# A change to a kernel

A Trainium2 kernel in raw Bass. Each change is traced through the code before it is run; then its result is given, and at the end why.

## The inputs

From the reference program:

~~~python
kernel_name = 'mk_seq_postln_d1_jaxref_r8_d7ed37'
~~~

The reference program's inputs, by name, type and shape:

~~~text
L0_attn_x: float32 [4, 1024, 128]
L0_attn_W_in: float32 [128, 416]
L0_attn_conv_k: float32 [4, 1, 160]
L0_attn_theta: float32 [1, 1, 32, 4, 8]
L0_attn_decay_slopes: float32 [28]
L0_attn_anchor_slopes: float32 [4]
L0_attn_score_scale: float32 [32]
L0_attn_W_re: float32 [4, 4]
L0_attn_W_im: float32 [4, 4]
L0_attn_norm_scale: float32 [8]
L0_attn_W_out: float32 [128, 128]
L0_ffn_router_w: float32 [8, 128]
L0_ffn_w_fc: float32 [8, 512, 128]
L0_ffn_w_proj: float32 [8, 128, 512]
L0_ffn_shared_fc: float32 [512, 128]
L0_ffn_shared_proj: float32 [128, 512]
~~~

## The kernel

This version passes the check below. Parts that the changes do not touch are left out, as marked.

~~~python
from contextlib import ExitStack
import concourse.bass as bass
from concourse import mybir
ALU = mybir.AluOpType
ACT = mybir.ActivationFunctionType
AX = mybir.AxisListType
F32 = mybir.dt.float32
F32R = mybir.dt.float32r
I32 = mybir.dt.int32
U32 = mybir.dt.uint32
P = 128
D = 128
B, L = 4, 1024
TPB = L // P
NT = B * TPB
K, H, M, KQ = 32, 4, 8, 4
REP = K // KQ
KH = K * H
# ... lines 19 to 21 left out
HALO = TAPS - 1
E, FF = 8, 512
FC = FF // P
NE = E + 1
GT = 4
NG = NT // GT
NTOK = B * L
NINV = 2
ROWS = 256
# ... lines 31 to 36 left out
def build(nc, x, W_in, conv_k, theta, decay_slopes, anchor_slopes, score_scale, W_re, W_im,
          norm_scale, W_out, router_w, w_fc, w_proj, shared_fc, shared_proj, tables, out):
    ctx = ExitStack()
    def sb(name, shape, dt=F32, c=ctx):
        return c.enter_context(nc.sbuf_tensor(name, shape, dt))
    def ps(name, shape, c):
        return c.enter_context(nc.psum_tensor(name, shape, F32))
    with ctx:
        x_tok = sb("x_tok", [P, NT + 1, D])
        xT = sb("xT", [P, 2, B, HALO + L + P], F32R)
        y_all = sb("y_all", [P, NT, KH])
        p_tok = sb("p_tok", [P, TPB, B, K])
        inv_den = sb("inv_den", [P, TPB, B, K])
        ident = sb("ident", [P, P])
        tri = sb("tri", [P, P])
# ... lines 52 to 54 left out
        w_out = sb("w_out", [P, D])
        routerT = sb("routerT", [P, E])
        half_pi = sb("half_pi", [P, 1])
        rows = sb("rows", [P, P + NT])
        x1_dram = nc.dram_tensor("x1_scratch", (NTOK, D), F32, kind="Internal").ap()
        pick_dram = nc.dram_tensor("pick_scratch", (2 * NTOK, D), F32, kind="Internal").ap()
        setup(nc, x, W_in, conv_k, theta, decay_slopes, anchor_slopes, score_scale, W_re, W_im,
# ... lines 62 to 68 stand in the diff
          thblk, w_out, routerT, half_pi, rows):
    with ExitStack() as c:
        def sb(name, shape, dt=F32):
            return c.enter_context(nc.sbuf_tensor("setup_" + name, shape, dt))
        def ps(name, shape):
            return c.enter_context(nc.psum_tensor("setup_" + name, shape, F32))
        def sem(name):
            return c.enter_context(nc.semaphore("setup_" + name))
# ... lines 77 to 122 left out
        x_high = sem("x_high")
        x_low = sem("x_low")
# ... lines 125 to 134 left out
        block = c.enter_context(nc.Block())
        N_SMALL = 7
        @block.sync
        def _(sp_):
            sp_.dma_start(ident[:], tables[:, 0:P]).then_inc(ident_in, 16)
            for b in range(B):
                sp_.dma_start(x_tok[:, b * TPB:(b + 1) * TPB, :],
                              x[b].rearrange("(j p) d -> p j d", p=P)).then_inc(x_in[b], 16)
            sp_.dma_start(tri[:], tables[:, P:2 * P]).then_inc(tabs_in, 16)
            sp_.dma_start(dist[:], tables[:, 2 * P:2 * P + L]).then_inc(tabs_in, 16)
            sp_.dma_start(rows[:], tables[:, 2 * P + L:]).then_inc(tabs_in, 16)
            sp_.wait_ge(tabs_in, 48)
        @block.scalar
        def _(act):
            act.dma_start(w_in[:], W_in).then_inc(w_arrived, 16)
            with nc.allow_non_contiguous_dma(reason="small parameter rows"):
# ... lines 151 to 162 left out
                act.dma_start(w_out[:], W_out).then_inc(small_in, 16)
                act.dma_start(r_w[:], router_w).then_inc(small_in, 16)
            for g in range(2 * B):
                act.wait_ge(x_turned, g + 1)
                b, half = g // 2, g % 2
                nc.scalar.copy(xT[:, 0, b, HALO + half * 512:HALO + (half + 1) * 512], pst[g % 2][:]
                               ).then_inc(x_high, 1)
# ... lines 170 to 177 left out
            nc.scalar.copy(wconv[:, 0], wconv_f[:]).then_inc(made_high, 1)
            act.wait_ge(made, 2)
            nc.scalar.copy(thblk[:, 0], th_f[:]).then_inc(made_high, 1)
# ... lines 181 to 183 left out
            nc.scalar.copy(p_tok[:].rearrange("p j b k -> p (j b k)"), pp[:]).then_inc(p_kept, 1)
            act.wait_ge(made, 3)
            nc.scalar.copy(wq[:, 0], wq_f[:].rearrange("p i q m -> p (i q m)")).then_inc(made_high, 1)
        @block.gpsimd
        def _(pool):
# ... lines 189 to 216 left out
            nc.gpsimd.tensor_tensor(wq_f[:, 1], wq_f[:, 1], wq_t[:, 1], ALU.subtract).then_inc(made, 1)
# ... lines 218 to 224 left out
        def _(pe):
            pe.wait_ge(ident_in, 16)
            def turn(g):
# ... lines 228 to 230 left out
                if g >= 2:
                    pe.wait_ge(x_low, g - 1)
# ... lines 233 to 236 left out
            def scores(b):
                pe.wait_ge(x_low, 2 * b + 2)
# ... lines 239 to 258 left out
            nc.tensor.transpose(pt[:, 0:E], r_w[:], ident[0:E, 0:E]).then_inc(r_turned, 1)
# ... lines 260 to 274 left out
        def _(dve):
# ... lines 276 to 292 left out
            nc.vector.tensor_tensor(ws[:, 1], ws_f[:], ws[:, 0].bitcast(F32), ALU.subtract).then_inc(folded, 1)
# ... lines 294 to 296 left out
            def low(g):
                b, half = g // 2, g % 2
                dve.wait_ge(x_high, g + 1)
                hi = xT[:, 0, b, HALO + half * 512:HALO + (half + 1) * 512]
                nc.vector.tensor_tensor(xT[:, 1, b, HALO + half * 512:HALO + (half + 1) * 512],
                                        pst[g % 2][:], hi.bitcast(F32), ALU.subtract).then_inc(x_low, 1)
# ... lines 303 to 353 left out
            for j in range(1, TPB - 1):
                dve.wait_ge(cum_done, j)
                nc.vector.tensor_tensor(cum[:, j], cum[:, j - 1], pt_v[:, j], ALU.add).then_inc(cum_done, 1)
# ... lines 357 to 361 left out
def memory(nc, xT, y_all, p_tok, inv_den, tri, wconv, wq, thblk, half_pi):
    with ExitStack() as c:
        def sb(name, shape, dt=F32):
            return c.enter_context(nc.sbuf_tensor("memory_" + name, shape, dt))
        def ps(name, shape):
            return c.enter_context(nc.psum_tensor("memory_" + name, shape, F32))
        def sem(name):
            return c.enter_context(nc.semaphore("memory_" + name))
# ... lines 370 to 406 left out
        block = c.enter_context(nc.Block())
# ... lines 408 to 416 left out
        def _(pe):
# ... lines 418 to 465 left out
            def body(step, first, last):
                for b in range(B):
                    if not (last and b + 3 >= B):
                        phases(*ahead(step, b, 3))
                    if not last:
                        values(*ahead(step, b, 4))
                    sums(step, b, first, last)
            steps(pe, front, body)
        @block.scalar
        def _(act):
            def k_part(step, b, lead=False):
# ... lines 477 to 480 left out
                nc.scalar.copy(k_st[:, s, 0, :], pk[:]).then_inc(k_high, 1)
            def rounding(step, b, lead=False):
# ... lines 483 to 490 left out
                nc.scalar.copy(query[:, b, :], pq[:]).then_inc(q_kept, 1)
# ... lines 492 to 503 left out
            def rows(step, b, h, first):
# ... lines 505 to 537 left out
        def _(dve):
# ... lines 539 to 549 left out
            def fraction(step, b, lead=False):
# ... lines 551 to 554 left out
                nc.vector.scalar_tensor_tensor(frac[:, s, :], rounded[:, s, :], -ROUND, ph[:],
                                               ALU.add, ALU.subtract).then_inc(frac_done, 1)
# ... lines 557 to 587 left out
            def body(step, first, last):
                if not first:
                    dve.wait_ge(inverted, 1)
                for b in range(B):
                    if not (last and b + 3 >= B):
                        fraction(*ahead(step, b, 3))
                    if not last:
                        x_part(*ahead(step, b, 4))
                        k_part(*ahead(step, b, 4))
                    read_out(step, b, first)
            steps(dve, front, body)
        @block.gpsimd
        def _(pool):
            def weigh(step, b, lead, first):
# ... lines 602 to 611 left out
                if not first:
                    pool.wait_ge(wfeat_done, i + 1)
                    pool.wait_ge(rows_kept, 2 * (i - B) + 2)
                    nc.gpsimd.sem_inc(carry_due, 1)
                    pool.dma_start(wfeat[0:1, s].rearrange("p h c -> p (h c)"),
                                   last_rows[P - 1:P, b, :], accum_op=ALU.add).then_inc(carried[b], 16)
            for b in range(B):
                weigh(0, b, b < 2, True)
# ... lines 620 to 626 stand in the diff
        w2 = ctx.enter_context(nc.sbuf_tensor("w2", [P, NE, FC, D], F32))
        logits = ctx.enter_context(nc.sbuf_tensor("logits", [P, NT, E], F32))
        weight = ctx.enter_context(nc.sbuf_tensor("weight", [P, 2, NT], F32))
# ... lines 630 to 641 stand in the diff
            return c.enter_context(nc.sbuf_tensor("project_" + name, shape, dt))
        def ps(name, shape):
            return c.enter_context(nc.psum_tensor("project_" + name, shape, F32))
        def sem(name):
            return c.enter_context(nc.semaphore("project_" + name))
        w_nat = sb("w_nat", [P, 2, 2, FC, D])
        sy = sb("sy", [P, GT * KH])
        syT = sb("syT", [P, GT, P])
        res = sb("res", [P, GT, D])
        stats = sb("stats", [P, GT, 6])
        mv = sb("mv", [P, GT, 2])
        std = sb("std", [P, GT])
        rstd = sb("rstd", [P, GT])
# ... lines 655 to 669 stand in the diff
        w_low = sem("w_low")
        silu_done = sem("silu_done")
        sy_ready = sem("sy_ready")
# ... lines 673 to 679 left out
        rstd_done = sem("rstd_done")
        xn_done = sem("xn_done")
        xnT_done = sem("xnT_done")
# ... lines 683 to 696 stand in the diff
            front()
            body(0, 0, 2)
            body(1, 1, 2)
            with eng.Fori(2, NG - 3, 2) as g:
                body(g, 0, 2)
                body(g + 1, 1, 2)
            body(NG - 2, 0, 1)
            body(NG - 1, 1, 0)
        @block.sync
        def _(sp):
# ... lines 707 to 712 left out
            def body(g, s, left):
                if left:
                    sp.wait_ge(turned, 2 * g + 2)
                    load(g + 2, 1 - s, w_fc[bass.ds(g + 1, 1), :, :].rearrange("o f d -> (o f) d"),
                         w_proj[bass.ds(g + 1, 1), :, :].rearrange("o d f -> (o d) f"))
                sp.wait_ge(xn_done, g + 1)
                sp.dma_start(x1_dram[bass.ds(g * (GT * P), GT * P), :].rearrange("(t p) d -> p t d", p=P), xn[:, s]
                             ).then_inc(stored[s], 16)
# ... lines 721 to 724 left out
        def _(pe):
# ... lines 726 to 736 left out
            def turn_y(g):
                pe.wait_ge(sy_ready, g + 1)
                if not (isinstance(g, int) and g == 0):
                    pe.wait_ge(res_done, g)
                for t in range(GT):
                    last = nc.tensor.transpose(pa[:, t * P:(t + 1) * P], sy[:, t * KH:(t + 1) * KH], ident[:])
                last.then_inc(yT_done, 1)
            def proj(g):
                pe.wait_ge(yT_kept, g + 1)
                for t in range(GT):
                    last = nc.tensor.matmul(pa[:, t * D:(t + 1) * D], syT[:, t, :], w_out[:], start=True, stop=True)
# ... lines 748 to 753 stand in the diff
            def route_x(g):
                pe.wait_ge(xnT_kept, g + 1)
                if not (isinstance(g, int) and g == 0):
                    pe.wait_ge(log_kept, g)
# ... lines 758 to 782 stand in the diff
                proj(0)
                turn_y(1)
                turn_x(0, 0)
# ... lines 786 to 793 stand in the diff
                    turn_x(g + 1, 1 - s)
                turn(g + 1, s, 16 * (g - s) + 32 + 32 * s)
                if left > 1:
# ... lines 797 to 803 stand in the diff
            def keep(n, e):
                act.wait_ge(turned, 2 * n + 1)
                nc.scalar.copy(w1[:, 0, bass.ds(e, 1), :].rearrange("p o f -> p (o f)"), pw[0][:]).then_inc(w_kept, 1)
                act.wait_ge(turned, 2 * n + 2)
                nc.scalar.copy(w2[:, bass.ds(e, 1)].rearrange("p o c d -> p (o c d)"), pw[1][:]).then_inc(w_kept, 1)
            def keep_y(g):
                act.wait_ge(yT_done, g + 1)
                nc.scalar.copy(syT[:].rearrange("p t c -> p (t c)"), pa[:]).then_inc(yT_kept, 1)
# ... lines 812 to 831 stand in the diff
            def front():
                silu(0)
                silu(1)
                keep_y(0)
                for n in range(2, NG):
                    silu(n)
# ... lines 838 to 865 stand in the diff
            def low(n, e):
                dve.wait_ge(w_kept, 2 * n + 1)
                nc.vector.tensor_tensor(w1[:, 1, bass.ds(e, 1), :].rearrange("p o f -> p (o f)"), pw[0][:],
                                        w1[:, 0, bass.ds(e, 1), :].rearrange("p o f -> p (o f)").bitcast(F32),
                                        ALU.subtract).then_inc(w_low, 1)
            def take_y(g, first):
                if first:
                    dve.wait_ge(silu_done, 1)
                else:
                    dve.wait_ge(silu_done, 2 if isinstance(g, int) and g == 1 else NG)
# ... lines 876 to 878 left out
            def measure(g, first):
# ... lines 880 to 890 left out
                nc.vector.sem_inc(stats_due, 1)
# ... lines 892 to 895 left out
                dve.wait_ge(std_done, g + 1)
                nc.vector.reciprocal(rstd[:], std[:]).then_inc(rstd_done, 1)
            def normalise(g, s):
# ... lines 899 to 915 stand in the diff
                nc.vector.tensor_copy(logits[:, bass.ds(g * GT, GT), :].rearrange("p t e -> p (t e)"), pl[:]
                                      ).then_inc(log_kept, 1)
            def front():
                take_y(0, True)
                take_y(1, False)
                measure(0, True)
# ... lines 922 to 928 stand in the diff
                keep_logits(0)
            def body(g, s, left):
# ... lines 931 to 937 stand in the diff
                if left:
# ... lines 939 to 947 stand in the diff
def route(nc, logits, tri, rows, weight, take, put, expert):
    TP = 8
    TURNS = 2 * NT // TP
    COLS = SLOTS + SLOTS % 2
    MOST = NTOK // ROWS
    with ExitStack() as c:
        def sb(name, shape, dt=F32):
            return c.enter_context(nc.sbuf_tensor("route_" + name, shape, dt))
        def ps(name, shape):
            return c.enter_context(nc.psum_tensor("route_" + name, shape, F32))
        def sem(name):
            return c.enter_context(nc.semaphore("route_" + name))
# ... lines 960 to 996 left out
        block = c.enter_context(nc.Block())
# ... lines 998 to 1006 left out
        def _(act):
            act.wait_ge(shifted, 1)
            nc.scalar.activation(prob[:], tmp[:], ACT.Exp).then_inc(exp_done, 1)
        @block.tensor
        def _(pe):
# ... lines 1012 to 1015 left out
            def body(n, s, first, last):
                pe.wait_ge(hotA, n + 1)
                pe.wait_ge(hotB, n + 1)
                for u in range(TP):
                    end = nc.tensor.matmul(plist[:], oneA[:, s, u, :], oneB[:, s, u, :], start=(first and u == 0),
                                           stop=(last and u == TP - 1))
                end.then_inc(listed, 1)
# ... lines 1023 to 1030 left out
        def _(pool):
            vv = val[:].rearrange("p r i -> p (r i)")
            def body(n, s, first):
                pool.wait_ge(hotH, n + 1)
                if not first:
                    pool.wait_ge(listed, n - 1)
                nc.gpsimd.tensor_tensor(oneB[:, s], oneH[:, s],
                                        vv[:, bass.ds(n * TP, TP)].unsqueeze(2).broadcast_to([P, TP, COLS]), ALU.mult
                                        ).then_inc(hotB, 1)
            pool.wait_ge(valued, 1)
            turns(pool, body)
        @block.vector
        def _(dve):
# ... lines 1044 to 1058 left out
            nc.vector.tensor_tensor(tmp[:], logits[:], over_e(mx[:, 0]), ALU.subtract).then_inc(shifted, 1)
# ... lines 1060 to 1071 left out
            nc.vector.tensor_tensor(sel[:], oh[:, 0], oh[:, 1], ALU.add).then_inc(sel_done, 1)
# ... lines 1073 to 1107 left out
            def body(n, s, first):
                if not first:
                    dve.wait_ge(listed, n - 1)
                nc.vector.tensor_tensor(oneA[:, s], iota.unsqueeze(1).broadcast_to([P, TP, P]),
                                        lv[:, bass.ds(n * TP, TP)].unsqueeze(2).broadcast_to([P, TP, P]), ALU.is_equal
                                        ).then_inc(hotA, 1)
                if not first:
                    dve.wait_ge(hotB, n - 1)
                nc.vector.tensor_tensor(oneH[:, s], iota[:, 0:COLS].unsqueeze(1).broadcast_to([P, TP, COLS]),
                                        hv[:, bass.ds(n * TP, TP)].unsqueeze(2).broadcast_to([P, TP, COLS]),
                                        ALU.is_equal).then_inc(hotH, 1)
# ... lines 1119 to 1122 left out
            link(nc.vector.tensor_tensor(sl[:, 1], sl[:, 1], sl[:, 0], ALU.max))
            link(nc.vector.tensor_scalar(sl[:, 1], sl[:, 1], -1.0, None, ALU.add))
            nc.vector.tensor_scalar(take[:, 0:SLOTS], sl[:, 1], 0.0, None, ALU.max)
            link(nc.vector.tensor_scalar(sl[:, 2], sl[:, 0], 0.0, float(NTOK), ALU.is_lt, ALU.mult))
# ... lines 1127 to 1135 stand in the diff
        def ps(name, shape):
            return c.enter_context(nc.psum_tensor("routed_" + name, shape, F32))
        def sem(name):
            return c.enter_context(nc.semaphore("routed_" + name))
        take_st = sb("take_st", [P, U, HALVES], U32)
        put_st = sb("put_st", [P, U, HALVES], U32)
        xg = sb("xg", [P, U, HALVES, D])
        xs = sb("xsr", [P, 2, 2, ROWS], F32R)
        w1c = sb("w1c", [P, U, 2, FF], F32R)
        w2c = sb("w2c", [P, U, FC, D])
# ... lines 1146 to 1154 stand in the diff
        scatter_due = sem("scatter_due")
        gathered = [sem(f"gathered{u}") for u in range(U)]
        scattered = [sem(f"scattered{u}") for u in range(U)]
        turned = sem("x_turned_r")
        x_high = sem("x_high_r")
        x_low = sem("x_low_r")
        w_ready = sem("w_ready")
        up_done = sem("up_done_r")
        rel_done = sem("rel_done_r")
# ... lines 1164 to 1180 stand in the diff
            return isinstance(t, int) and t < n
        def passes(t, u):
            return (16 * HALVES // U) * (t - u) + 16 * HALVES
        @block.gpsimd
        def _(pool):
            def gather(t, u):
                pool.wait_ge(take_ready, t + 1)
                if not early(t, U):
                    pool.wait_ge(turned, t - U + 1)
                pool.sem_inc(gather_due, 1)
                for h in range(HALVES):
                    nc.gpsimd.indirect_dma_start(
                        out=xg[:, u, h, :], out_offset=None, in_=x1_dram,
                        in_offset=bass.IndirectOffsetOnAxis(ap=take_st[:, u, h:h + 1], axis=0)
                    ).then_inc(gathered[u], 16)
# ... lines 1196 to 1202 stand in the diff
                pool.wait_ge(put_ready, t + 1)
                pool.sem_inc(scatter_due, 1)
                for h in range(HALVES):
                    nc.gpsimd.indirect_dma_start(
                        out=pick_dram, in_=ob[:, u, h, :], in_offset=None,
                        out_offset=bass.IndirectOffsetOnAxis(ap=put_st[:, u, h:h + 1], axis=0),
                        bounds_check=2 * NTOK - 1, oob_is_err=False).then_inc(scattered[u], 16)
            tiles(pool, front, body)
            for u in range(U):
                pool.wait_ge(scattered[u], 16 * HALVES * len(range(u, TILES, U)))
        @block.tensor
# ... lines 1214 to 1223 stand in the diff
                pe.wait_ge(x_low, t + 1)
                pe.wait_ge(w_ready, t + 1)
                for q in range(FC):
                    if q % 2 == 0 and not early(t, 2):
                        pe.wait_ge(rel_done, 2 * (t - 2) + q // 2 + 1)
                    for m, (a, w) in enumerate(((0, 0), (1, 0), (0, 1))):
                        last = nc.tensor.matmul(ph[s][:, q * ROWS:(q + 1) * ROWS], w1c[:, u, w, q * P:(q + 1) * P],
                                                xs[:, s, a, :], start=(m == 0), stop=(m == 2))
                    if q % 2:
                        last.then_inc(up_done, 1)
# ... lines 1234 to 1257 stand in the diff
            def high(t, u):
# ... lines 1259 to 1265 stand in the diff
                    o = h * 2 * ROWS
                    act.wait_ge(up_done, 2 * t + h + 1)
                    if not early(t, 1):
                        act.wait_ge(hid_done, 2 * t + h - 1)
                    nc.scalar.activation(rel[:, h, :], ph[s][:, o:o + 2 * ROWS], ACT.Relu).then_inc(rel_done, 1)
            def squared(t, u):
                s = u % 2
                for h in range(2):
                    o = h * 2 * ROWS
                    act.wait_ge(rel_done, 2 * t + h + 1)
# ... lines 1276 to 1293 stand in the diff
            def take_part(t, u):
                if not early(t, U):
                    dve.wait_ge(gathered[u], passes(t - U, u))
                nc.vector.tensor_copy(take_st[:, u, :], take[:, bass.ds(t * HALVES, HALVES)]).then_inc(take_ready, 1)
            def put_part(t, u):
                if not early(t, U):
                    dve.wait_ge(scattered[u], passes(t - U, u))
                nc.vector.tensor_copy(put_st[:, u, :], put[:, bass.ds(t * HALVES, HALVES)]).then_inc(put_ready, 1)
            def weights(t, u):
                e = dve.value_load(expert[0:1, bass.ds(t, 1)], min_val=0, max_val=E - 1)
                if not early(t, U):
                    dve.wait_ge(down_done, t - U + 1)
                nc.vector.tensor_copy(w1c[:, u], w1[:, :, bass.ds(e, 1), :].rearrange("p a o f -> p a (o f)").bitcast(F32))
                nc.vector.tensor_copy(w2c[:, u], w2[:, bass.ds(e, 1)].rearrange("p o c d -> p (o c) d")
# ... lines 1308 to 1316 stand in the diff
                for t in range(2):
# ... lines 1318 to 1324 stand in the diff
                    weights(t + 3, (u + 3) % U)
                if not beyond(t, 2):
                    low(t + 2, (u + 2) % U)
# ... lines 1328 to 1336 stand in the diff
        def sb(name, shape, dt=F32):
            return c.enter_context(nc.sbuf_tensor("finish_" + name, shape, dt))
        def sem(name):
            return c.enter_context(nc.semaphore("finish_" + name))
        pick = sb("pick", [P, 2, 2, GT, D])
        one = sb("one", [P, 2, GT, D])
        two = sb("two", [P, 2, GT, D])
        res = sb("resf", [P, 2, GT, D])
# ... lines 1345 to 1365 left out
        block = c.enter_context(nc.Block())
        def groups(eng, front, body):
            front()
            body(0, 0)
            body(1, 1)
            with eng.Fori(2, NG - 3, 2) as g:
                body(g, 0)
                body(g + 1, 1)
            body(NG - 2, 0)
            body(NG - 1, 1)
        def early(g, n):
            return isinstance(g, int) and g < n
        @block.sync
        def _(sp):
# ... lines 1380 to 1387 left out
            def store(g, s):
                sp.wait_ge(xo_done, g + 1)
                sp.wait_ge(xo_part, g + 1)
                sp.dma_start(ov[bass.ds(g * GT, GT)].rearrange("j p d -> p j d"), xo[:, s]).then_inc(stored[s], 16)
# ... lines 1392 to 1403 left out
        def _(pool):
            def body(g, s):
                pool.wait_ge(picked[s], 16 * (g - s) + 32)
                if not early(g, 2):
                    pool.wait_ge(res_done, g - 1)
                wv = weight[:, 0, bass.ds(g * GT, GT)].unsqueeze(2).broadcast_to([P, GT, D])
                nc.gpsimd.tensor_tensor(one[:, s], pick[:, s, 0], wv, ALU.mult).then_inc(one_scaled, 1)
                pool.wait_ge(one_scaled, g + 1)
                nc.gpsimd.tensor_tensor(one[:, s], one[:, s], y_all[:, bass.ds(g * GT, GT), :], ALU.add
                                        ).then_inc(one_done, 1)
            groups(pool, lambda: None, body)
        @block.scalar
        def _(act):
# ... lines 1417 to 1438 left out
            def body(g, s):
                root(g, s)
                if not (isinstance(g, int) and g >= NG - 2):
                    second(g + 2, s)
                normalise(g, s)
            groups(act, front, body)
        @block.vector
        def _(dve):
            nc.vector.memset(eps[:], EPS).then_inc(eps_set, 1)
            def add(g, s):
# ... lines 1449 to 1453 left out
                nc.vector.tensor_tensor(res[:, s], one[:, s], two[:, s], ALU.add).then_inc(res_done, 1)
            def measure(g, s):
# ... lines 1456 to 1460 left out
                nc.vector.sem_inc(stats_done, 1)
# ... lines 1462 to 1464 left out
            def invert(g, s):
# ... lines 1466 to 1473 left out
                nc.vector.tensor_scalar(xo[:, s, t, :], res[:, s, t, :], mv[:, s, t, 0:1], rstd[:, s, t:t + 1],
                                        ALU.subtract, ALU.mult).then_inc(xo_part, 1)
# ... lines 1476 to 1478 left out
            def body(g, s):
                more = not (isinstance(g, int) and g == NG - 1)
                if more:
                    add(g + 1, 1 - s)
                invert(g, s)
                if more:
                    measure(g + 1, 1 - s)
# ... lines 1486 to 1510 left out
~~~

## The check

Each version is built for the chip and then run in the instruction-level simulator with its race detector on. The run must end, and the outputs must be finite and agree with the reference within bounds. A version can fail by a data race, a semaphore race, a deadlock, NaN or inf, wrong values, a read of memory that it has not written, or a refusal by the build. The simulator fills memory that was never written with NaN and refuses most reads of bytes that still belong to an earlier tile.

## Change 1, to the kernel above

~~~diff
--- before.py
+++ after.py
@@ -62,7 +62,8 @@
               norm_scale, W_out, router_w, tables, x_tok, xT, p_tok, inv_den, ident, tri, wconv, wq,
               thblk, w_out, routerT, half_pi, rows)
         memory(nc, xT, y_all, p_tok, inv_den, tri, wconv, wq, thblk, half_pi)
-        mixture(nc, x_tok, y_all, ident, tri, rows, w_out, routerT, w_fc, w_proj, shared_fc, shared_proj,
+        x1T = xT[:].rearrange("p a b l -> p a (b l)")[:, :, 0:NTOK]
+        mixture(nc, x_tok, x1T, y_all, ident, tri, rows, w_out, routerT, w_fc, w_proj, shared_fc, shared_proj,
                 x1_dram, pick_dram, out)
 def setup(nc, x, W_in, conv_k, theta, decay_slopes, anchor_slopes, score_scale, W_re, W_im,
           norm_scale, W_out, router_w, tables, x_tok, xT, p_tok, inv_den, ident, tri, wconv, wq,
@@ -620,7 +621,7 @@
             with pool.Fori(1, TPB) as step:
                 for b in range(B):
                     weigh(step, b, False, False)
-def mixture(nc, x_tok, y_all, ident, tri, rows, w_out, routerT, w_fc, w_proj, shared_fc, shared_proj,
+def mixture(nc, x_tok, x1T, y_all, ident, tri, rows, w_out, routerT, w_fc, w_proj, shared_fc, shared_proj,
             x1_dram, pick_dram, out):
     with ExitStack() as ctx:
         w1 = ctx.enter_context(nc.sbuf_tensor("w1", [P, 2, NE, FF], F32R))
@@ -630,12 +631,12 @@
         take = ctx.enter_context(nc.sbuf_tensor("take", [P, SLOTS + ROWS // P], U32))
         put = ctx.enter_context(nc.sbuf_tensor("put", [P, SLOTS], U32))
         expert = ctx.enter_context(nc.sbuf_tensor("expert", [1, TILES], I32))
-        project(nc, x_tok, y_all, ident, w_out, routerT, w_fc, w_proj, shared_fc, shared_proj, w1, w2,
+        project(nc, x_tok, x1T, y_all, ident, w_out, routerT, w_fc, w_proj, shared_fc, shared_proj, w1, w2,
                 logits, x1_dram)
         route(nc, logits, tri, rows, weight, take, put, expert)
-        routed(nc, ident, w1, w2, take, put, expert, x1_dram, pick_dram)
+        routed(nc, x1T, y_all, ident, w1, w2, take, put, expert, x1_dram, pick_dram)
         finish(nc, y_all, weight, pick_dram, out)
-def project(nc, x_tok, y_all, ident, w_out, routerT, w_fc, w_proj, shared_fc, shared_proj, w1, w2,
+def project(nc, x_tok, x1T, y_all, ident, w_out, routerT, w_fc, w_proj, shared_fc, shared_proj, w1, w2,
             logits, x1_dram):
     with ExitStack() as c:
         def sb(name, shape, dt=F32):
@@ -655,15 +656,10 @@
         eps = sb("eps", [P, 1])
         xn = sb("xn", [P, 2, GT, D])
         xnT = sb("xnT", [P, GT, P])
-        xs = sb("xs", [P, 2, 2, GT * P], F32R)
-        rel = sb("rel", [P, FC, GT * P])
-        hid = sb("hid", [P, FC, GT * P])
         pw = [ps(f"pw{m}", [P, 512]) for m in range(2)]
         pa = ps("pa", [P, 512])
         pb = ps("pb", [P, 512])
         pl = ps("pl", [P, GT * E])
-        phid = [ps(f"phid{i}", [P, GT * P]) for i in range(2)]
-        pout = ps("pout", [P, GT * D])
         w_in = [sem(f"w_in_slot{i}") for i in range(2)]
         turned = sem("w_turned")
         w_kept = sem("w_kept")
@@ -683,14 +679,9 @@
         xnT_kept = sem("xnT_kept")
         xs_high = sem("xs_high")
         xs_done = sem("xs_done")
+        x1_kept = sem("x1_kept")
         log_done = sem("log_done")
         log_kept = sem("log_kept")
-        up_done = sem("up_done")
-        rel_done = sem("rel_done")
-        hid_done = sem("hid_done")
-        hid_act = sem("hid_act")
-        down_done = sem("down_done")
-        acc_done = sem("acc_done")
         stored = [sem(f"stored{i}") for i in range(2)]
         block = c.enter_context(nc.Block())
         def groups(eng, front, body):
@@ -748,6 +739,8 @@
                 last.then_inc(proj_done, 1)
             def turn_x(g, s):
                 pe.wait_ge(xn_done, g + 1)
+                if not (isinstance(g, int) and g == 0):
+                    pe.wait_ge(xs_done, g)
                 for t in range(GT):
                     last = nc.tensor.transpose(pb[:, t * P:(t + 1) * P], xn[:, s, t, :], ident[:])
                 last.then_inc(xnT_done, 1)
@@ -758,25 +751,6 @@
                 for t in range(GT):
                     last = nc.tensor.matmul(pl[:, t * E:(t + 1) * E], xnT[:, t, :], routerT[:], start=True, stop=True)
                 last.then_inc(log_done, 1)
-            def up(g, s, q, first):
-                if q == 0:
-                    pe.wait_ge(xs_done, g + 1)
-                if not (first and q < 2):
-                    pe.wait_ge(rel_done, g * FC + q - 1)
-                for m, (a, w) in enumerate(((0, 0), (1, 0), (0, 1))):
-                    last = nc.tensor.matmul(phid[q % 2][:], w1[:, w, E, q * P:(q + 1) * P], xs[:, s, a, :],
-                                            start=(m == 0), stop=(m == 2))
-                last.then_inc(up_done, 1)
-            def down(g, first):
-                pe.wait_ge(hid_done, (g + 1) * (FC - 1))
-                pe.wait_ge(hid_act, g + 1)
-                if not first:
-                    pe.wait_ge(acc_done, g)
-                for t in range(GT):
-                    for q in range(FC):
-                        last = nc.tensor.matmul(pout[:, t * D:(t + 1) * D], hid[:, q, t * P:(t + 1) * P],
-                                                w2[:, E, q, :], start=(q == 0), stop=(q == FC - 1))
-                last.then_inc(down_done, 1)
             def front():
                 turn(0, 1, 32, True)
                 turn_y(0)
@@ -786,8 +760,6 @@
                 proj(1)
                 route_x(0)
             def body(g, s, left):
-                for q in range(FC):
-                    up(g, s, q, isinstance(g, int) and g == 0)
                 if left > 1:
                     turn_y(g + 2)
                 if left:
@@ -797,7 +769,6 @@
                     proj(g + 2)
                 if left:
                     route_x(g + 1)
-                down(g, isinstance(g, int) and g == 0)
             groups(pe, front, body)
         @block.scalar
         def _(act):
@@ -812,20 +783,13 @@
             def root(g):
                 act.wait_ge(var_done, g + 1)
                 nc.scalar.activation(std[:], mv[:, :, 1], ACT.Sqrt, bias=eps[:]).then_inc(std_done, 1)
-            def keep_x(g, first):
+            def keep_x(g, s):
                 act.wait_ge(xnT_done, g + 1)
-                if not first:
+                if not (isinstance(g, int) and g == 0):
                     act.wait_ge(log_done, g)
-                    act.wait_ge(xs_done, g)
                 nc.scalar.copy(xnT[:].rearrange("p t c -> p (t c)"), pb[:]).then_inc(xnT_kept, 1)
-            def relu(g, q, first):
-                act.wait_ge(up_done, g * FC + q + 1)
-                if q == 0 and not first:
-                    act.wait_ge(down_done, g)
-                nc.scalar.activation(rel[:, q, :], phid[q % 2][:], ACT.Relu).then_inc(rel_done, 1)
-            def square(g):
-                act.wait_ge(rel_done, g * FC + FC)
-                nc.scalar.activation(hid[:, FC - 1, :], rel[:, FC - 1, :], ACT.Square).then_inc(hid_act, 1)
+                nc.scalar.copy(x1T[:, 0, bass.ds(g * (GT * P), GT * P)], pb[:]).then_inc(xs_high, 1)
+                nc.scalar.copy(y_all[:, bass.ds(g * GT, GT), :], xn[:, s]).then_inc(x1_kept, 1)
             def silu(n):
                 v = y_all[:, n * GT:(n + 1) * GT, :]
                 nc.scalar.activation(v, v, ACT.Silu).then_inc(silu_done, 1)
@@ -838,28 +802,17 @@
                 keep(0, E)
                 root(0)
                 keep_y(1)
-                keep_x(0, True)
+                keep_x(0, 0)
                 root(1)
             def body(g, s, left):
-                for q in range(FC):
-                    relu(g, q, isinstance(g, int) and g == 0)
                 if left > 1:
                     keep_y(g + 2)
-                square(g)
                 if left:
-                    keep_x(g + 1, False)
+                    keep_x(g + 1, 1 - s)
                 keep(g + 1, g)
                 if left > 1:
                     root(g + 2)
             groups(act, front, body)
-        @block.gpsimd
-        def _(pool):
-            def body(g, s, left):
-                for q in range(FC - 1):
-                    pool.wait_ge(rel_done, g * FC + q + 1)
-                    nc.gpsimd.tensor_tensor(hid[:, q, :], rel[:, q, :], rel[:, q, :], ALU.mult
-                                            ).then_inc(hid_done, 1)
-            groups(pool, lambda: None, body)
         @block.vector
         def _(dve):
             nc.vector.memset(eps[:], EPS)
@@ -899,17 +852,16 @@
                 dve.wait_ge(rstd_done, g + 1)
                 if not (isinstance(g, int) and g < 2):
                     dve.wait_ge(stored[s], 8 * (g - s))
-                    dve.wait_ge(acc_done, g - 1)
+                    dve.wait_ge(x1_kept, g - 1)
+                    dve.wait_ge(xnT_done, g - 1)
                 for t in range(GT):
                     last = nc.vector.tensor_scalar(xn[:, s, t, :], res[:, t, :], mv[:, t, 0:1], rstd[:, t:t + 1],
                                                    ALU.subtract, ALU.mult)
                 last.then_inc(xn_done, 1)
-            def split(g, s):
-                dve.wait_ge(xnT_kept, g + 1)
-                xv = xnT[:].rearrange("p t c -> p (t c)")
-                nc.vector.tensor_copy(xs[:, s, 0, :], xv).then_inc(xs_high, 1)
+            def low_x(g):
                 dve.wait_ge(xs_high, g + 1)
-                nc.vector.tensor_tensor(xs[:, s, 1, :], xv, xs[:, s, 0, :].bitcast(F32), ALU.subtract
+                cols = bass.ds(g * (GT * P), GT * P)
+                nc.vector.tensor_tensor(x1T[:, 1, cols], pb[:], x1T[:, 0, cols].bitcast(F32), ALU.subtract
                                         ).then_inc(xs_done, 1)
             def keep_logits(g):
                 dve.wait_ge(log_done, g + 1)
@@ -922,7 +874,7 @@
                 low(0, E)
                 invert(0)
                 normalise(0, 0)
-                split(0, 0)
+                low_x(0)
                 measure(1, False)
                 invert(1)
                 normalise(1, 1)
@@ -931,7 +883,7 @@
                 if left > 1:
                     take_y(g + 2, False)
                 if left:
-                    split(g + 1, 1 - s)
+                    low_x(g + 1)
                 low(g + 1, g)
                 if left > 1:
                     measure(g + 2, False)
@@ -939,9 +891,6 @@
                     keep_logits(g + 1)
                 if left > 1:
                     invert(g + 2)
-                dve.wait_ge(down_done, g + 1)
-                nc.vector.tensor_tensor(y_all[:, bass.ds(g * GT, GT), :].rearrange("p t c -> p (t c)"), pout[:],
-                                        xn[:, s].rearrange("p t c -> p (t c)"), ALU.add).then_inc(acc_done, 1)
                 if left > 1:
                     normalise(g + 2, s)
             groups(dve, front, body)
@@ -1127,9 +1076,10 @@
             link(nc.vector.tensor_tensor(sl[:, 1], sl[:, 1], sl[:, 2], ALU.add))
             link(nc.vector.tensor_scalar(sl[:, 2], sl[:, 0], 0.0, float(4 * NTOK), ALU.is_equal, ALU.mult))
             nc.vector.tensor_tensor(put[:], sl[:, 1], sl[:, 2], ALU.add)
-def routed(nc, ident, w1, w2, take, put, expert, x1_dram, pick_dram):
+def routed(nc, x1T, y_all, ident, w1, w2, take, put, expert, x1_dram, pick_dram):
     HALVES = ROWS // P
     U = 4
+    HF = FC // 2
     with ExitStack() as c:
         def sb(name, shape, dt=F32):
             return c.enter_context(nc.sbuf_tensor("routed_" + name, shape, dt))
@@ -1146,9 +1096,13 @@
         rel = sb("relr", [P, 2, 2 * ROWS])
         hid = sb("hidr", [P, 2, FC * ROWS])
         ob = sb("ob", [P, U, HALVES, D])
-        px = [ps(f"px{i}", [P, ROWS]) for i in range(2)]
+        srel = sb("srel", [P, 2, HF * ROWS])
+        shid = sb("shid", [P, FC * ROWS])
+        px = ps("px", [P, ROWS])
         ph = [ps(f"phr{i}", [P, FC * ROWS]) for i in range(2)]
-        po = [ps(f"por{i}", [P, HALVES * D]) for i in range(2)]
+        po = ps("por", [P, HALVES * D])
+        sph = ps("sph", [P, HF * ROWS])
+        spo = ps("spo", [P, HALVES * D])
         take_ready = sem("take_ready")
         put_ready = sem("put_ready")
         gather_due = sem("gather_due")
@@ -1164,17 +1118,24 @@
         hid_done = sem("hid_done_r")
         down_done = sem("down_done_r")
         kept = sem("kept")
+        HEAD = 2
+        s_up_done = sem("s_up_done")
+        s_rel_done = sem("s_rel_done")
+        s_hid_done = sem("s_hid_done")
+        s_down_done = sem("s_down_done")
+        s_added = sem("s_added")
         block = c.enter_context(nc.Block())
         LAST = TILES // U * U if TILES % U else TILES - U
+        assert (LAST - U) * ROWS // 2 == NTOK
         def tiles(eng, front, body):
             front()
             for u in range(U):
-                body(u, u)
+                body(u, u, None)
             with eng.Fori(U, LAST - U + 1, U) as t:
                 for u in range(U):
-                    body(t + u, u)
+                    body(t + u, u, t + (u - U))
             for u in range(TILES - LAST):
-                body(LAST + u, u)
+                body(LAST + u, u, None)
         def beyond(t, n):
             return isinstance(t, int) and t + n >= TILES
         def early(t, n):
@@ -1196,7 +1157,7 @@
             def front():
                 for t in range(U):
                     gather(t, t)
-            def body(t, u):
+            def body(t, u, k):
                 if not beyond(t, U):
                     gather(t + U, u)
                 pool.wait_ge(kept, t + 1)
@@ -1214,10 +1175,10 @@
         def _(pe):
             def turn(t, u):
                 pe.wait_ge(gathered[u], passes(t, u))
-                if not early(t, 2):
-                    pe.wait_ge(x_low, t - 1)
+                if not early(t, 1):
+                    pe.wait_ge(x_low, t)
                 for h in range(HALVES):
-                    last = nc.tensor.transpose(px[u % 2][:, h * P:(h + 1) * P], xg[:, u, h, :], ident[:])
+                    last = nc.tensor.transpose(px[:, h * P:(h + 1) * P], xg[:, u, h, :], ident[:])
                 last.then_inc(turned, 1)
             def up(t, u):
                 s = u % 2
@@ -1234,24 +1195,49 @@
             def down(t, u):
                 s = u % 2
                 pe.wait_ge(hid_done, 2 * t + 2)
-                if not early(t, 2):
-                    pe.wait_ge(kept, t - 1)
+                if not early(t, 1):
+                    pe.wait_ge(kept, t)
                 for h in range(HALVES):
                     for q in range(FC):
-                        last = nc.tensor.matmul(po[s][:, h * D:(h + 1) * D],
+                        last = nc.tensor.matmul(po[:, h * D:(h + 1) * D],
                                                 hid[:, s, q * ROWS + h * P:q * ROWS + (h + 1) * P],
                                                 w2c[:, u, q, :], start=(q == 0), stop=(q == FC - 1))
                 last.then_inc(down_done, 1)
+            def shared_up(k, h):
+                pe.wait_ge(s_rel_done, k + HEAD)
+                for q in range(HF):
+                    c0 = (h * HF + q) * P
+                    for m, (a, w) in enumerate(((0, 0), (1, 0), (0, 1))):
+                        last = nc.tensor.matmul(sph[:, q * ROWS:(q + 1) * ROWS], w1[:, w, E, c0:c0 + P],
+                                                x1T[:, a, bass.ds((k - h) * P, ROWS)], start=(m == 0), stop=(m == 2))
+                last.then_inc(s_up_done, 1)
+            def shared_down(k):
+                pe.wait_ge(s_hid_done, k + HEAD + 1)
+                pe.wait_ge(s_added, k + HEAD - 1)
+                for h in range(HALVES):
+                    for q in range(FC):
+                        last = nc.tensor.matmul(spo[:, h * D:(h + 1) * D],
+                                                shid[:, q * ROWS + h * P:q * ROWS + (h + 1) * P],
+                                                w2[:, E, q, :], start=(q == 0), stop=(q == FC - 1))
+                last.then_inc(s_down_done, 2)
             def front():
+                nc.tensor.sem_inc(s_up_done, HEAD)
+                nc.tensor.sem_inc(s_down_done, HEAD)
                 turn(0, 0)
                 turn(1, 1)
                 up(0, 0)
-            def body(t, u):
+            def body(t, u, k):
+                if k is not None and u % 2:
+                    shared_up(k, 1)
                 if not beyond(t, 1):
                     up(t + 1, (u + 1) % U)
+                if k is not None and u % 2 == 0:
+                    shared_up(k, 0)
                 if not beyond(t, 2):
                     turn(t + 2, (u + 2) % U)
                 down(t, u)
+                if k is not None and u % 2:
+                    shared_down(k)
             tiles(pe, front, body)
         @block.scalar
         def _(act):
@@ -1259,7 +1245,7 @@
                 act.wait_ge(turned, t + 1)
                 if not early(t, 2):
                     act.wait_ge(up_done, 2 * (t - 2) + 2)
-                nc.scalar.copy(xs[:, u % 2, 0, :], px[u % 2][:]).then_inc(x_high, 1)
+                nc.scalar.copy(xs[:, u % 2, 0, :], px[:]).then_inc(x_high, 1)
             def rectified(t, u):
                 s = u % 2
                 for h in range(2):
@@ -1276,18 +1262,38 @@
                     if h == 0 and not early(t, 2):
                         act.wait_ge(down_done, t - 1)
                     nc.scalar.activation(hid[:, s, o:o + 2 * ROWS], rel[:, h, :], ACT.Square).then_inc(hid_done, 1)
+            def shared_relu(k, h):
+                act.wait_ge(s_up_done, k + HEAD + 1)
+                act.wait_ge(s_hid_done, k + HEAD - 1)
+                nc.scalar.activation(srel[:, h, :], sph[:], ACT.Relu).then_inc(s_rel_done, 1)
+            def shared_square(k, h):
+                act.wait_ge(s_rel_done, k + HEAD + 1)
+                act.wait_ge(s_down_done, k - h + HEAD)
+                nc.scalar.activation(shid[:, h * HF * ROWS:(h + 1) * HF * ROWS], srel[:, h, :], ACT.Square
+                                     ).then_inc(s_hid_done, 1)
             def front():
+                nc.scalar.sem_inc(s_rel_done, HEAD)
+                nc.scalar.sem_inc(s_hid_done, HEAD)
                 high(0, 0)
                 high(1, 1)
                 rectified(0, 0)
                 squared(0, 0)
-            def body(t, u):
+            def body(t, u, k):
+                if k is not None and u % 2:
+                    shared_relu(k, 1)
                 if not beyond(t, 1):
                     rectified(t + 1, (u + 1) % U)
+                if k is not None:
+                    if u % 2:
+                        shared_square(k, 1)
+                    else:
+                        shared_relu(k, 0)
                 if not beyond(t, 2):
                     high(t + 2, (u + 2) % U)
                 if not beyond(t, 1):
                     squared(t + 1, (u + 1) % U)
+                if k is not None and u % 2 == 0:
+                    shared_square(k, 0)
             tiles(act, front, body)
         @block.vector
         def _(dve):
@@ -1308,9 +1314,15 @@
                                       ).then_inc(w_ready, 1)
             def low(t, u):
                 dve.wait_ge(x_high, t + 1)
-                nc.vector.tensor_tensor(xs[:, u % 2, 1, :], px[u % 2][:], xs[:, u % 2, 0, :].bitcast(F32), ALU.subtract
+                nc.vector.tensor_tensor(xs[:, u % 2, 1, :], px[:], xs[:, u % 2, 0, :].bitcast(F32), ALU.subtract
                                         ).then_inc(x_low, 1)
+            def shared_add(k):
+                dve.wait_ge(s_down_done, k + HEAD + 1)
+                v = y_all[:, bass.ds(k - 1, HALVES), :]
+                nc.vector.tensor_tensor(v, spo[:].rearrange("p (h d) -> p h d", h=HALVES), v, ALU.add
+                                        ).then_inc(s_added, 2)
             def front():
+                nc.vector.sem_inc(s_added, HEAD)
                 for t in range(4):
                     take_part(t, t)
                 put_part(0, 0)
@@ -1318,7 +1330,7 @@
                     weights(t, t)
                     low(t, t)
                 weights(2, 2)
-            def body(t, u):
+            def body(t, u, k):
                 if not beyond(t, 4):
                     take_part(t + 4, u)
                 if not beyond(t, 3):
@@ -1328,9 +1340,11 @@
                 dve.wait_ge(down_done, t + 1)
                 if not early(t, U):
                     dve.wait_ge(scattered[u], passes(t - U, u))
-                nc.vector.tensor_copy(ob[:, u].rearrange("p h d -> p (h d)"), po[u % 2][:]).then_inc(kept, 1)
+                nc.vector.tensor_copy(ob[:, u].rearrange("p h d -> p (h d)"), po[:]).then_inc(kept, 1)
                 if not beyond(t, 1):
                     put_part(t + 1, (u + 1) % U)
+                if k is not None and u % 2:
+                    shared_add(k)
             tiles(dve, front, body)
 def finish(nc, y_all, weight, pick_dram, out):
     with ExitStack() as c:
~~~

### Trace

1. Hunks in order.
   - Line 62: `x1T` is a view of `xT`, both halves `a`, columns 0 to 4095. It is passed into `mixture`, `project` and `routed`.
   - `project` loses `xs`, `rel`, `hid`, `phid`, `pout`, six semaphores, PE `up`/`down`, ACT `relu`/`square`, the gpsimd part and the DVE accumulate. It gains `x1_kept`.
   - `turn_x` waits `xs_done`. `keep_x` makes three copies. `split` becomes `low_x`, and `normalise` has new waits.
   - `routed`: `px` and `po` become single. `srel`, `shid`, `sph`, `spo` and five `s_*` semaphores with `HEAD = 2` are new. The bodies take `k`, and PE, ACT and DVE gain shared steps.

2. The view. `xT` is `[P, 2, B, HALO + L + P]`, so `(b l)` is one contiguous run of 4*(HALO+1152) elements, above 4096. Group g writes columns 512g to 512g+511, and eight groups cover 0 to 4095 in both halves (`xs_high` copy, `xs_done` subtract). `xT` lives in the outer context, so no later tensor aliases it, and its earlier readers sit in the `setup` and `memory` blocks. Every byte is written before `shared_up` reads it.

3. PSUM bank `pb`. Can `turn_x(g+1)` overwrite it early? It has two ACT readers and one DVE reader. `low_x(g)` waits `xs_high >= g+1`, then increments `xs_done`; `turn_x(g+1)` waits `xs_done >= g+1`. The first ACT copy is covered too: `route_x(g)` waited `xnT_kept >= g+1` earlier on PE. DVE reads `pb` after the second ACT copy, and ACT's third copy reads only `xn`. The Trainium skill (PSUM page) counts even read against read on one bank as a collision. ACT is strict FIFO and its last `pb` read raises `xs_high`, so the pair is separated.

4. `xnT` has only PE as reader now. `keep_x(g)` waits `log_done >= g`, meaning `route_x(g-1)` is done. The removed `xs_done` wait protected `split`, which is gone. Closed.

5. `xn` slots. `normalise(2, 0)` needs the store, transpose and copy of group 0: `stored[0] >= 16`, `x1_kept >= 1`, `xnT_done >= 1`. For g=7, s=1: 48, 6 and 6, meaning three stores and groups 0 to 5. These match; the slot for `keep_x(g+1, 1 - s)` is the parity of g+1.

6. `y_all` overwritten by ACT: is group g still needed by `take_y(g)` or its silu? `take_y(g)` waits silu, and its result goes through `sy_ready`, `yT_done`, `yT_kept`, the projection, `xn_done` and `xnT_done` before `keep_x(g)` runs. The body of `take_y` is partly left out, but the chain leads from its result. Shapes agree: KH = D = 128. `y_all` then holds x1, and the shared part is added later, so the removed sum is rebuilt.

7. Order in `project`, front: `turn_x(0)` has no `xs_done` wait; ACT `keep_x(0, 0)`; DVE `low_x(0)`; then `measure(1)`. PE's `proj(1)` follows `turn_x(0)` and needs nothing from `low_x`. Body g: PE `turn_x(g+1)` needs `low_x(g)` from DVE's body g-1 (or front). `normalise(g+2)` needs `keep_x(g)`, from ACT's body g-1 (or front). No cycle. The removed semaphores appear in no printed wait; unprinted lines of `project` are not judged.

8. Trips of `routed`. The assertion gives (LAST-4)*128 = 4096, so LAST = 36. It holds if TILES is 39 or 40; SLOTS and TILES are left out. `Fori(4, 33, 4)` runs t = 4 to 32, so k = 0 to 31. Pairs (0,1) to (30,31) make sixteen blocks of 256 tokens. Last: columns 3840 to 4095; `bass.ds(k - 1, 2)` gives tiles 30 and 31. First, k=1: tiles 0 and 1. Inside bounds.

9. Shared counts.
   - `shared_up(k)` waits `s_rel_done >= k+2`: relus 0 to k-1. At k=0 the head of 2 meets it.
   - `shared_relu(k)` waits `s_up_done >= k+3`: ups 0 to k. It also waits `s_hid_done >= k+1`: squares through k-2, the last user of `srel[:, h]`.
   - `shared_square(k,h)` waits `s_down_done >= k-h+2`. For k=3, h=1 that is 4: head plus one down of 2, freeing `shid`.
   - `shared_down(31)` waits `s_hid_done >= 34` = 2+32 and `s_added >= 32` = 2+15*2.
   - `shared_add(31)` waits `s_down_done >= 34` = 2+16*2.
   
   Each semaphore has one producing engine, and its head increment precedes the others there. No other increment can satisfy a wait.
   
   Is the step of 2 legal? The Trainium skill's overview says compute semaphores increment by 1, while DMAs use 16. It does not show that another amount is refused, so a small risk of refusal remains.

10. Deadlock in an even body, t=6, k=2. PE: `up(7)`, `shared_up(2,0)` (needs relu 1, early in ACT body 5), `turn(8)`, `down(6)`. ACT: `rectified(7)`, `shared_relu(2,0)`, `high(8)`, `squared(7)`, `shared_square(2,0)`, the last needing `shared_down(1)` at the end of PE body 5. That down needs square 1, which stands in ACT body 5 after `rectified(6)`, and `up(6)` precedes it on PE. Odd, t=7, k=3: `shared_up(3,1)` needs relu 2 from ACT body 6. `shared_down(3)` needs square 3, behind `rectified(8)`, which needs `up(8)` earlier on PE. DVE adds only after `kept`, and the down comes after `down(7)`. No cycle.

11. Single `px`: `turn(t)` waits `x_low >= t`, so tile t-1 has been read by ACT and then DVE. In the front, `turn(1)` waits for `low(0)`, which DVE issues before `weights(1)`. `turn(t+2)` needs `low(t+1)`, in DVE body t-1 before its `down_done` wait. Single `po`: `down(t)` waits `kept >= t`, tile t-1, copied in DVE body t-1. That copy needs `down(t-1)` and an older scatter; the scatter needs `kept` and `put_ready` of its own tile. No cycle.

12. PSUM in `routed`, bank by bank: `px` 1, `ph` 2+2, `po` 1, `sph` 1 (2048 bytes), `spo` 1 is 8 of 8. Before it was 2+4+2 = 8. Each tensor fits if given whole banks, and the raw bytes are 13 KiB of 16. Groups in `sph` and `spo` run one after another, so a `start` clears no open sum.

13. SBUF in `routed`: `srel` and `shid` add 8 KiB per partition. Visible persistent tensors come to about 135 KiB and the `routed` ones to about 56 KiB, near 191 KiB against about 208. `wconv`, `wq` and `thblk` are left out, so the total is not exact, but about 17 KiB stands free for them.

14. Operands. `w1[:, w, E, ...]` and `x1T` are both F32R, with 256 columns per matmul. `shid` and `w2` are both F32. `shared_add` has one PSUM input. ACT reads `sph` and DVE reads `spo`, both legal. `w1`/`w2` slot E is filled by `keep(0, E)` and `low(0, E)` in `project`. The extra loop-dependent addresses and wait values need registers; nothing printed bounds them.

15. Weighing: no ordering fault appears. The riskiest new access is `turn_x` overwriting `pb` while DVE still subtracts from it, closed by `pe.wait_ge(xs_done, g)`. What remains is a build refusal over space, registers or the increment of 2, none of it shown by the printed lines. The version is expected to pass.

Verdict before the run: it passes the check (chance of passing: 84 in 100).

### Result

The version passed the check.

## Why change 1 passed

A near version failed with a data race:

~~~text
PsumBankConflict: PSUM bank conflict (core 0): PE WRITE(routed_px) and the earlier Activation READ(routed_px) both use PSUM bank 0, partitions 0-31, and nothing orders them: the earlier instruction is Activation instruction #346 and engine PE is only synchronized with Activation instructions through #345.
Prior Instruction I-3591 : ACT TensorCopy wait:S[routed_x_turned_r]>=1 out=[dt.float32r@routed_xsr_set:[[1024, 128], [1, 256]]] in=[dt.float32@routed_px_set:[[512, 128], [1, 256]]]  update:S[routed_x_high_r]++1
[cut]
~~~

From that version to this one (the hunks that bear on the fault; 2 others are left out):

~~~diff
--- before.py
+++ after.py
@@ -1099,9 +1099,7 @@
         srel = sb("srel", [P, 2, HF * ROWS])
         shid = sb("shid", [P, FC * ROWS])
-        px2 = ps("px", [P, 2, ROWS])
-        px = [px2[:, i, :] for i in range(2)]
+        px = ps("px", [P, ROWS])
         ph = [ps(f"phr{i}", [P, FC * ROWS]) for i in range(2)]
-        po2 = ps("por", [P, 2, HALVES * D])
-        po = [po2[:, i, :] for i in range(2)]
+        po = ps("por", [P, HALVES * D])
         sph = ps("sph", [P, HF * ROWS])
         spo = ps("spo", [P, HALVES * D])
@@ -1178,8 +1176,8 @@
             def turn(t, u):
                 pe.wait_ge(gathered[u], passes(t, u))
-                if not early(t, 2):
-                    pe.wait_ge(x_low, t - 1)
+                if not early(t, 1):
+                    pe.wait_ge(x_low, t)
                 for h in range(HALVES):
-                    last = nc.tensor.transpose(px[u % 2][:, h * P:(h + 1) * P], xg[:, u, h, :], ident[:])
+                    last = nc.tensor.transpose(px[:, h * P:(h + 1) * P], xg[:, u, h, :], ident[:])
                 last.then_inc(turned, 1)
             def up(t, u):
@@ -1248,5 +1246,5 @@
                 if not early(t, 2):
                     act.wait_ge(up_done, 2 * (t - 2) + 2)
-                nc.scalar.copy(xs[:, u % 2, 0, :], px[u % 2][:]).then_inc(x_high, 1)
+                nc.scalar.copy(xs[:, u % 2, 0, :], px[:]).then_inc(x_high, 1)
             def rectified(t, u):
                 s = u % 2
@@ -1317,5 +1315,5 @@
             def low(t, u):
                 dve.wait_ge(x_high, t + 1)
-                nc.vector.tensor_tensor(xs[:, u % 2, 1, :], px[u % 2][:], xs[:, u % 2, 0, :].bitcast(F32), ALU.subtract
+                nc.vector.tensor_tensor(xs[:, u % 2, 1, :], px[:], xs[:, u % 2, 0, :].bitcast(F32), ALU.subtract
                                         ).then_inc(x_low, 1)
             def shared_add(k):
~~~

The tightest place is the single `px` in `routed`. PE writes it in `turn`, ACT reads it in `high`, then DVE reads it in `low`. `if not early(t, 1): pe.wait_ge(x_low, t)` makes `turn(t)` wait for `low` of tile t-1. `low` itself waits `x_high >= t`, so both readers of tile t-1 are finished.

The near version kept two halves of one tensor, `px2 = ps("px", [P, 2, ROWS])`. That is 2*256*4 = 2048 bytes, one bank. Its `turn` skipped the wait for t < 2 and later waited only for tile t-2.

The message names the ACT copy that waits `routed_x_turned_r >= 1` and reads a tensor with row 512: `high(0, 0)`. The PE write is cut from the message; likely it is `turn(1, 1)`, which had no `x_low` wait. The halves hold different bytes, but the message counts the bank. The Trainium skill's PSUM page gives the same rule per bank and 32-partition quadrant, and says disjoint columns collide too.

In `project`, `pe.wait_ge(xs_done, g)` does the same work for `pb`. What removing it would do is not run.

On a chip. No chip run of this version is shown, and a pass in the simulator leaves that open.

The trace in hindsight. The forecast was right. Step 11 decided it: it tied `turn(t)` to `x_low >= t` and so to both readers of `px`, the order the near version lacked. Step 15 named `pb` as riskiest; step 3's chain for it holds.

Step 8's "It holds if TILES is 39 or 40" is true but incomplete. With `TILES // U * U if TILES % U else TILES - U`, LAST is 36 for TILES 37, 38, 39 or 40.

The pass settles, for this build and simulator, the open doubts about an increment of 2, SBUF space, registers and the unprinted lines of `project`. Steps 6, 7, 8 and 13 rested partly on left-out lines.

To carry over. When PSUM double buffers are merged to free banks, check that the next PE write waits for the last reader of the previous tile, from tile 1 on. Two halves inside one bank are not two buffers, since the conflict is judged by bank and partitions, not by bytes.
